# A change to a kernel

A Trainium2 kernel in raw Bass. Each change is traced through the code before it is run; then its result is given, and at the end why.

## The inputs

From the reference program:

~~~python
kernel_name = 'mk_xattn_ffn_d1_seqx_r4_d99a1c'
~~~

The reference program's inputs, by name, type and shape:

~~~text
x: float32 [2, 1024, 256]
ctx_1024: float32 [2, 154, 256]
mask_BxSxS2_bk0: bool [2, 1024, 154]
L0_xattn_Wq: float32 [256, 256]
L0_xattn_Wkv: float32 [256, 512]
L0_xattn_Wproj: float32 [256, 256]
L0_xattn_bproj: float32 [256]
L0_ffn_router_w: float32 [8, 256]
L0_ffn_w1: float32 [8, 256, 1024]
L0_ffn_b1: float32 [8, 1024]
L0_ffn_w2: float32 [8, 1024, 256]
L0_ffn_b2: float32 [8, 256]
~~~

## The kernel

This version passes the check below. Parts that the changes do not touch are left out, as marked.

~~~python
from contextlib import ExitStack
import concourse.bass as bass
from concourse import mybir
F32 = mybir.dt.float32
F32R = mybir.dt.float32r
BF16 = mybir.dt.bfloat16
I32 = mybir.dt.int32
U8 = mybir.dt.uint8
ALU = mybir.AluOpType
ACT = mybir.ActivationFunctionType
AX_X = mybir.AxisListType.X
P = 128
NEG = -1.0e30
EPS = 1e-5
HEADS = 16
STAGES = [
# ... lines 17 to 23 stand in the diff
    def __init__(self, engine, semaphore):
        self.engine, self.semaphore, self.n = engine, semaphore, 0
    def up(self, instruction):
        instruction.then_inc(self.semaphore, 1)
        self.n += 1
    def settle(self):
        self.engine.wait_ge(self.semaphore, self.n)
def small_jobs(tiles):
    jobs = []
    for stage, c in STAGES:
# ... lines 34 to 41 left out
        if stage == "small":
            jobs += [(("rT",), "act"), (("b1T",), "act")]
        if stage == "mix":
            if c:
                jobs += route_jobs(c - 1, tiles)
            if c < 3:
                jobs += [(("max", c + 1), "act")]
        if stage == "fold":
            jobs += [(("fold", c, t), "dve") for t in range(tiles)]
        if stage == "route":
            jobs += route_jobs(c, tiles)
        if stage == "assign":
            jobs += [(("cum",), "dve"), (("slots",), "dve")]
    return jobs
def route_jobs(c, tiles):
    return [(("nT", c, t), "act") for t in range(tiles)] + [(("logits", c), "dve")]
def build(nc, x, ctx, mask, wq, wkv, wproj, bproj, router, w1, b1, w2, b2, out):
    B, N, D = x.shape
    M = ctx.shape[1]
    H = HEADS
    DH = D // H
    E, _, F = w1.shape
    KC = D // P
    HH = H // KC
    G = H // 2
    CH = 512
    NCH = B * N // CH
    PER_B = N // CH
    TT = CH // P
    T = B * N // P
    MR = M - P
    RP = 32
    MP = P + RP
    UN = 10
    AU = 5
    CAP = max(-(-3 * B * N // (2 * E)), 1)
    JT = CAP // P
    J = E * JT
    FC = F // P
# ... lines 81 to 87 stand in the diff
    x_t = x.rearrange("b (t p) d -> p (b t) d", p=P)
    mask_t = mask.rearrange("b (t p) m -> p (b t) m", p=P)
    out_rows = out.rearrange("b n d -> (b n) d")
    out_t = out.rearrange("b (t p) d -> p (b t) d", p=P)
    rows = nc.dram_tensor("rows", [NTOK, ROW], F32, kind="Internal").ap()
    rows_t = rows.rearrange("(t p) d -> p t d", p=P)
    q_dram = nc.dram_tensor("q_dram", [2, 2, D, CH], F32, kind="Internal").ap()
    m_dram = nc.dram_tensor("m_dram", [2, H, CH], F32, kind="Internal").ap()
    k_dram = nc.dram_tensor("k_dram", [B, 2, D, MP], F32, kind="Internal").ap()
    jobs = small_jobs(TT)
    job_at = {name: n for n, (name, _) in enumerate(jobs)}
    with ExitStack() as stack:
        def make(scope):
            def sb(name, shape, dt=F32):
                return scope.enter_context(nc.sbuf_tensor(name, shape, dt))
            return sb
        sb = make(stack)
        def sem(name):
            return stack.enter_context(nc.semaphore(name))
        bank = [stack.enter_context(nc.psum_tensor(f"bank{i}", [P, 512], F32)) for i in range(8)]
        a_bank, st_bank, o_bank, z_bank, small_bank = bank[0:2], bank[2:4], bank[4], bank[5], bank[6:8]
        t_bank, y_bank, h_bank = bank[0:2], bank[2:4], bank[4:8]
        ident = sb("ident", [P, P])
        xr = sb("xr", [P, T, ROW])
        b1T = sb("b1T", [P, E * FC])
        tok = sb("tok", [P, J])
# ... lines 114 to 123 stand in the diff
        wq_sb = sa("wq_sb", [P, KC, D])
        wkv_sb = sa("wkv_sb", [P, KC, 2 * D])
        wp_sb = sa("wp_sb", [P, KC, D])
        bp_sb = sa("bp_sb", [P, D])
        r_sb = sa("r_sb", [E, D])
        rT = sa("rT", [P, KC, E])
        b1_sb = sa("b1_sb", [E * FC, P])
        headsel = sa("headsel", [P, HH])
        pairsel = sa("pairsel", [P, 2, P])
        z_main = sa("z_main", [P, 2, RP])
        z_rest = sa("z_rest", [P, 2, RP])
        neghalf = sa("neghalf", [P, TT])
        lane = sa("lane", [P, P])
        part = sa("part", [P, 1])
        tileno = sa("tileno", [P, T, J])
        first = sa("first", [P, TT, E])
        ebase = sa("ebase", [P, T, E])
        ctx_sb = sa("ctx_sb", [P, B, 2, D])
# ... lines 142 to 150 stand in the diff
        negm = sa("negm", [P, T, P + 4 * RP], BF16)
        maskT = [sa(f"maskT{i}", [P, 2, CH], BF16) for i in range(2)]
        stats = sa("stats", [P, TT, 6])
        mv = sa("mv", [P, TT, 2])
        var = sa("var", [P, TT])
        rstd = sa("rstd", [P, TT])
        var2 = sa("var2", [P, TT])
        xn = sa("xn", [P, TT, D])
# ... lines 159 to 170 stand in the diff
        xn2T = sa("xn2T", [P, TT, KC, P])
        lg = sa("lg", [P, TT, E])
        lmax = sa("lmax", [P, TT])
        below = sa("below", [P, TT, E])
        lex = sa("lex", [P, TT, E])
        lsum = sa("lsum", [P, TT])
        rank = sa("rank", [P, TT, E])
        best = sa("best", [P, TT])
# ... lines 179 to 184 stand in the diff
        pslot = sa("pslot", [P, T])
        spare = negm[:, :, :].rearrange("p t m -> p (t m)")
        psel = spare[:, 0:T * P].rearrange("p (t m) -> p t m", t=T)
        what = spare[:, T * P:T * (P + 3 * J)].rearrange("p (t c j) -> p t c j", t=T, c=3)
# ... lines 189 to 201 stand in the diff
        l_ks = [sem(f"l_ks{b}") for b in range(B)]
        l_qs = [sem(f"l_qs{i}") for i in range(2)]
        l_max = [sem(f"l_max{i}") for i in range(2)]
        l_qd, l_kd, l_md = sem("l_qd"), sem("l_kd"), sem("l_md")
        l_rows, l_out, l_b2 = sem("l_rows"), sem("l_out"), sem("l_b2")
        l_w = [sem(f"l_w{s}") for s in range(2)]
        l_gather = [sem(f"l_gather{s}") for s in range(2)]
        l_store = [sem(f"l_store{j}") for j in range(JT)]
        pool_step, dve_step = sem("pool_step"), sem("dve_step")
        consts_made, mask_made, xn_made, rstd_made, xb_made, zeros_made = (
            sem("consts_made"), sem("mask_made"), sem("xn_made"), sem("rstd_made"), sem("xb_made"), sem("zeros_made"))
        small_full, small_act, small_dve = sem("small_full"), sem("small_act"), sem("small_dve")
        scan_full, scan_read = sem("scan_full"), sem("scan_read")
        st_full, exp_done, pv_done, att_made = sem("st_full"), sem("exp_done"), sem("pv_done"), sem("att_made")
        stats_made, qhi_made, qlo_made, khi_made, kdhi_made, klo_made = (
            sem("stats_made"), sem("qhi_made"), sem("qlo_made"), sem("khi_made"), sem("kdhi_made"), sem("klo_made"))
        v_made, sel_made, max_made, x1_made, xn2_made = sem("v_made"), sem("sel_made"), sem("max_made"), sem("x1_made"), sem("xn2_made")
# ... lines 219 to 224 stand in the diff
        def pv_batch_of(u):
            return min(u // 4, 2)
        def act_count(name):
            return sum(who == "act" for _, who in jobs[:job_at[name] + 1])
        def dve_count(name):
# ... lines 230 to 234 left out
        def _(sp):
            def load_x(c):
                sp.dma_start(xr[:, c * TT:(c + 1) * TT, 0:D], x_t[:, c * TT:(c + 1) * TT, :]).then_inc(l_x[c], 16)
            def keys(b):
# ... lines 239 to 244 left out
                for blk, part_ in enumerate((0, 0, 1)):
                    src = k_dram[b, part_].rearrange("(g a r) m -> a r g m", a=2, r=DH)
                    for a in range(2):
                        to = slice(32 * blk + DH * a, 32 * blk + DH * (a + 1))
                        sp.dma_start(ks_main[b][to, :, a, :].bitcast(F32), src[a, :, :, 0:P]).then_inc(l_ks[b], 16)
                        for odd in range(2):
                            c0 = 2 * RP * odd + RP * a
                            sp.dma_start(ks_rest[b][to, odd:G:2, c0:c0 + RP].bitcast(F32),
                                         src[a, :, odd:G:2, P:MP]).then_inc(l_ks[b], 16)
            def proj(c):
# ... lines 255 to 260 left out
                if c >= 2:
                    sp.wait_ge(st_full, 2 * UN * (c - 1))
                sp.wait_ge(l_qd, 32 * (c + 1))
                for blk, part_ in enumerate((0, 1, 0)):
                    sp.dma_start(qs[c % 2][32 * blk:32 * blk + 32, :, :].bitcast(F32),
                                 q_dram[c % 2, part_].rearrange("(g r) n -> r g n", r=32)).then_inc(l_qs[c % 2], 16)
            def maxima(c):
# ... lines 268 to 270 left out
                if c >= 2:
                    sp.wait_ge(st_full, 2 * UN * (c - 1))
# ... lines 273 to 276 left out
                sp.dma_start(qs[c % 2][96:98, :, :].bitcast(F32), m_dram[c % 2].rearrange("(g a) n -> a g n", a=2)).then_inc(l_max[c % 2], 16)
            def store_rows(c):
                sp.wait_ge(gate_made, c + 1)
                sl = slice(c * TT, (c + 1) * TT)
                sp.dma_start(rows_t[:, sl, :], xr[:, sl, :]).then_inc(l_rows, 16)
                sp.dma_start(out_t[:, sl, :], xr[:, sl, 0:D]).then_inc(l_out, 16)
            def load_expert(e, s):
                e_ = bass.ds(e, 1) if not isinstance(e, int) else slice(e, e + 1)
                sp.dma_start(w1_sb[s][:, :, :], w1[e_].rearrange("e (k p) f -> p (e k) f", p=P)).then_inc(l_w[s], 16)
                sp.dma_start(w2_sb[s][:, :, :], w2[e_].rearrange("e (k p) d -> p (e k) d", p=P)).then_inc(l_w[s], 16)
# ... lines 287 to 289 left out
            sp.dma_start(ctx_sb[0:MR, :, 1, :], ctx[:, P:M, :].rearrange("b p d -> p b d")).then_inc(l_ctx, 16)
# ... lines 291 to 299 left out
            load_expert(0, 0)
            for stage, c in STAGES:
# ... lines 302 to 304 left out
                    proj(c)
                if stage == "scan":
                    maxima(c)
                if stage == "mix":
                    if c:
# ... lines 310 to 323 stand in the diff
            steps = Count(pool, pool_step)
            p = nc.gpsimd
            def make_consts():
                steps.up(p.memset(ident[:, :], 0.0))
                steps.up(p.memset(neghalf[:, :], -0.5))
                steps.settle()
                steps.up(p.affine_select(out=ident[:, :], in_=ident[:, :], compare_op=ALU.not_equal, fill=1.0,
                                         base=0, pattern=[[-1, P]], channel_multiplier=1))
                steps.up(p.memset(ctxT[:, :, M:MP], 0.0))
                steps.up(p.memset(headsel[:, :], 1.0))
                steps.settle()
                steps.up(p.affine_select(out=headsel[:, :], in_=headsel[:, :], compare_op=ALU.is_ge, fill=0.0,
                                         base=0, pattern=[[-DH, HH]], channel_multiplier=1))
                steps.settle()
                steps.up(p.affine_select(out=headsel[:, :], in_=headsel[:, :], compare_op=ALU.is_ge, fill=0.0,
                                         base=DH - 1, pattern=[[DH, HH]], channel_multiplier=-1))
                steps.up(p.tensor_copy(identb[:, :], ident[:, :]))
                steps.settle()
                p.memset(var2[:, :], 0.0).then_inc(consts_made, 1)
            def make_more_consts():
                steps.up(p.memset(negm[:, :, P:], 0.0))
                steps.settle()
                make_mask(0)
                steps.up(p.memset(onesb[:, :], 1.0))
                steps.up(p.memset(pairsel[:, :, :], 1.0))
                steps.settle()
                steps.up(p.affine_select(out=trib[:, :], in_=onesb[:, :], compare_op=ALU.is_ge, fill=0.0,
# ... lines 351 to 353 left out
                steps.settle()
                for t in (z_main, z_rest):
                    steps.up(p.memset(t[:, :, :], 0.0))
                for i in range(2):
                    steps.settle()
                    steps.up(p.memset(qs[i][96:P, :, :].bitcast(F32), 0.0))
                steps.settle()
                for a in range(2):
                    steps.up(p.memset(z_main[:, a, DH * a:DH * a + DH], 1.0))
                for i in range(4):
                    steps.settle()
                    steps.up(p.memset(z_rest[32 * i:32 * i + MR + 1, i // 2, DH * (i % 2):DH * (i % 2) + DH], 1.0))
                steps.settle()
                p.memset(var2[:, :], 0.0).then_inc(consts_made, 1)
            def make_late_consts():
# ... lines 369 to 372 left out
                steps.up(p.iota(tileno[:, :, :], pattern=[[1, T], [0, J]], base=0, channel_multiplier=0,
# ... lines 374 to 376 left out
                steps.up(p.iota(ebase[:, :, :], pattern=[[0, T], [JT, E]], base=0, channel_multiplier=0,
                                allow_small_or_imprecise_dtypes=True))
                steps.up(p.memset(xr[:, :, D + 2:ROW], 0.0))
                steps.settle()
                p.memset(var2[:, :], 0.0).then_inc(consts_made, 1)
            def make_mask(c):
                sl = slice(c * TT, (c + 1) * TT)
# ... lines 384 to 386 left out
                for i in range(4):
                    ins = p.tensor_scalar(negm[:, sl, P + RP * i:P + RP * i + MR], mask_sb[:, sl, P:M], NEG, None, ALU.mult)
                ins.then_inc(mask_made, 1)
            def norm(c):
                pool.wait_ge(stats_made, c + 1)
                steps.up(p.tensor_scalar(var[:, :], mv[:, :, 1], EPS, None, ALU.add))
                steps.settle()
                steps.up(p.tensor_tensor(rstd[:, :], var[:, :], neghalf[:, :], ALU.pow))
                steps.settle()
                if c:
                    pool.wait_ge(small_full, job_at[("xT", c - 1, KC - 1)] + 1)
                for t in range(TT):
                    ins = p.tensor_scalar(xn[:, t, :], xr[:, c * TT + t, 0:D], mv[:, t, 0:1], rstd[:, t:t + 1],
                                          ALU.subtract, ALU.mult)
# ... lines 401 to 408 left out
                for cc in {0: [], 1: [0, 1], 2: [2], 3: [3]}[c]:
                    pool.wait_ge(xn_made, cc + 1)
                    for t in range(cc * TT, (cc + 1) * TT):
                        ins = p.tensor_tensor(xr[:, t, 0:D], xr[:, t, 0:D], bp_sb[:, :], ALU.add)
                    ins.then_inc(xb_made, 1)
            def fold(c):
                sl = slice(c * TT, (c + 1) * TT)
                pool.wait_ge(x1_made, c + 1)
                steps.up(p.tensor_scalar(var2[:, :], xr[:, sl, D + 1], EPS, None, ALU.add))
                steps.settle()
                p.tensor_tensor(xr[:, sl, D + 1], var2[:, :], neghalf[:, :], ALU.pow).then_inc(rstd_made, 1)
            make_consts()
            for stage, c in STAGES:
# ... lines 422 to 425 left out
                if stage == "fold":
                    fold(c)
            pool.wait_ge(tok_made, 1)
            pool.wait_ge(l_rows, 16 * NCH)
            def gather(e):
                if e >= 2:
                    pool.wait_ge(l_gather[e % 2], 16 * JT * (e // 2))
                for j in range(JT * e, JT * (e + 1)):
# ... lines 434 to 437 left out
            pool.wait_ge(l_out, 16 * NCH)
            for e in range(E):
                if e + 2 < E:
                    gather(e + 2)
                for j in range(JT):
                    pool.wait_ge(y_made, JT * (e + 1) + j + 1)
                    p.indirect_dma_start(out_rows, bass.IndirectOffsetOnAxis(ap=tok_store[:, JT * e + j:JT * e + j + 1], axis=0),
                                         xg[:, JT * e + j, 0:D], None, bounds_check=NTOK - 1, oob_is_err=False).then_inc(l_store[j], 16)
# ... lines 446 to 448 left out
        def _(pe):
            mm, tr = nc.tensor.matmul, nc.tensor.transpose
# ... lines 451 to 505 left out
            def scan(c, i):
# ... lines 507 to 516 left out
                if u < 4:
                    half, h4 = divmod(u, 2)
                    m_ = negm[:, c * TT + t, 0:P].unsqueeze(1).to_broadcast([P, 4, P])
                    mm(ps[:, :], identb[:, :], m_, start=True, stop=False)
                    ins = mm(ps[:, :], q_hi[:, half, tok_], kd_hi[:, half, 4 * h4:4 * h4 + 4, 0:P], start=False, stop=True)
                else:
                    m_ = negm[:, c * TT + t, P:MP].unsqueeze(1).to_broadcast([P, H, RP])
                    mm(ps[:, :], identb[:, :], m_, start=True, stop=False)
                    for half in range(KC):
                        ins = mm(ps[:, half * HH * RP:(half + 1) * HH * RP], q_hi[:, half, tok_],
                                 kd_hi[:, half, :, P:MP], start=False, stop=(half == KC - 1))
                ins.then_inc(scan_full, 1)
            def maxima(c):
                pe.wait_ge(max_made, c + 1)
                ps = open_small(("max", c))
                for t in range(TT):
                    ins = tr(ps[0:H, t * P:(t + 1) * P], mxx[:, t, :], ident[:, :])
                ins.then_inc(small_full, 1)
            def scores(c, i):
                b, n = c // PER_B, 2 * UN * c + i
                half, u = divmod(i, UN)
# ... lines 538 to 550 left out
                mm(ps[:, :], identb[:, :], maskT[c % 2][:, 0 if a is not None else 1, :], start=True, stop=False)
                if a is not None:
                    g = half * (G // KC) + pair
                    ins = mm(ps[:, :], ks_main[b][:, g, a, :], qs[c % 2][:, g, :], start=False, stop=True)
                else:
                    for k in range(2):
                        g = half * (G // KC) + 2 * pair + k
                        ins = mm(ps[:, :], ks_rest[b][:, g, :], qs[c % 2][:, g, :], start=False, stop=(k == 1))
                ins.then_inc(st_full, 1)
            def values(c, half, batch):
                b, hf = c // PER_B, 2 * c + half
                pe.wait_ge(exp_done, UN * hf + (4, 8, 10)[batch])
# ... lines 563 to 567 left out
                for ps, main, rest in ((o_bank, v_main[b], v_rest[b]), (z_bank, None, None)):
                    for pair in range(G // KC):
                        rows_ = ps[32 * pair:32 * pair + 32, :]
                        if batch < 2:
                            h = half * HH + 2 * pair + batch
                            w = z_main[:, batch, :] if main is None else main[:, h, :]
                            ins = mm(rows_, w, pt[:, (UN * hf + 4 * batch + pair) % UN, :], start=(batch == 0), stop=False,
                                     skip_group_check=True)
                        else:
                            r = pair // 2
                            w = z_rest[:, pair % 2, :] if rest is None else rest[:, half * 2 + r, pair % 2, :]
                            ins = mm(rows_, w, pt[:, (UN * hf + 8 + r) % UN, :], start=False, stop=True, skip_group_check=True)
                ins.then_inc(pv_done, 1)
            def route(c):
# ... lines 582 to 589 left out
                for t in range(TT):
                    for k in range(KC):
                        ins = mm(ps[:, t * E:(t + 1) * E], xn2T[:, t, k, :], rT[:, k, :], start=(k == 0), stop=(k == KC - 1))
                ins.then_inc(small_full, 1)
            def mix(c):
                late = {(0, 0): 5, (0, 1): 9, (0, 2): 11, (1, 0): 15, (1, 1): 19}
                for i in range(2 * UN):
                    scores(c, i)
                    if c < NCH - 1:
                        scan(c + 1, i)
                    if c and i == ROUTE_AT:
                        route(c - 1)
# ... lines 602 to 605 left out
                if c < NCH - 1:
                    maxima(c + 1)
            def fold(c):
# ... lines 609 to 611 left out
                for t in range(TT):
                    ps = open_small(("fold", c, t))
                    for k in range(KC):
                        ins = mm(ps[:, 0:D], att[:, k, t * P:(t + 1) * P], wp_sb[:, k, :], start=(k == 0), stop=(k == KC - 1))
                    ins.then_inc(small_full, 1)
            def turn_small():
# ... lines 618 to 622 left out
                ps = open_small(("b1T",))
                tr(ps[:, 0:E * FC], b1_sb[:, :], ident[0:E * FC, 0:E * FC]).then_inc(small_full, 1)
            def assign():
                pe.wait_ge(onehot_made, NCH)
                ps = open_small(("cum",))
                all_ = onehot[:, :, :].rearrange("p t e -> p (t e)")
                mm(ps[:, 0:T * E], trib[:, :], all_, start=True, stop=False, skip_group_check=True)
# ... lines 630 to 635 stand in the diff
                for t in range(T):
                    ins = mm(ps[:, 0:3 * J], psel[:, t, :], what[:, t, :, :].rearrange("p c j -> p (c j)"),
                             start=(t == 0), stop=(t == T - 1))
                ins.then_inc(small_full, 1)
            for stage, c in STAGES:
# ... lines 641 to 652 left out
                if stage == "mix":
                    mix(c)
                if stage == "fold":
                    fold(c)
                if stage == "route":
                    route(c)
                if stage == "assign":
                    assign()
            def turn(e, s):
# ... lines 662 to 692 stand in the diff
                expert(it, 1, False)
            expert(E // 2 - 1, 0, False)
            expert(E // 2 - 1, 1, True)
        @block.scalar
        def _(act):
# ... lines 698 to 701 left out
            def proj(c):
                if c:
                    act.wait_ge(small_full, job_at[("q", c - 1, KC - 1)] + 1)
                for k in range(KC):
                    ps = full(("xT", c, k))
                    a.activation(xT[:, k, :], ps[:, :], ACT.Copy).then_inc(small_act, 1)
                for half in range(KC):
# ... lines 709 to 713 left out
                    a.activation(q_hi[:, half, :], ps[:, :], ACT.Copy).then_inc(qhi_made, 1)
            def keys(b):
# ... lines 716 to 718 left out
                a.activation(ctxT[:, :, 0:M], ps[:, 0:KC * MP].rearrange("p (k m) -> p k m", k=KC)[:, :, 0:M],
                             ACT.Copy).then_inc(small_act, 1)
                for half in range(KC):
# ... lines 722 to 725 left out
                    a.activation(k_hi[:, half, :], ps[:, 0:MP], ACT.Copy).then_inc(khi_made, 1)
            def turn_mask(c):
                ps = full(("maskT", c))
                if c >= 2:
                    act.wait_ge(st_full, 2 * UN * (c - 1))
                a.activation(maskT[c % 2][:, :, :].rearrange("p r n -> p (r n)"), ps[:, :].bitcast(BF16), ACT.Copy).then_inc(small_act, 1)
            def maxima(c):
# ... lines 733 to 735 left out
                a.activation(nmT[:, :], ps[0:H, :], ACT.Copy, scale=-1.0).then_inc(small_act, 1)
            def exponentials(c, i):
                n = 2 * UN * c + i
                hf, u = divmod(n, UN)
                act.wait_ge(st_full, n + 1)
                if hf:
                    act.wait_ge(pv_done, 3 * (hf - 1) + pv_batch_of(u) + 1)
                a.activation(pt[:, n % UN, :], st_bank[n % 2][:, :], ACT.Exp, scale=SCALE).then_inc(exp_done, 1)
            def route(c):
                for t in range(TT):
# ... lines 746 to 748 left out
                    a.activation(xn2T[:, t, :, :].rearrange("p k n -> p (k n)"), ps[:, 0:D], ACT.Copy).then_inc(small_act, 1)
                act.wait_ge(below_made, c + 1)
                a.activation(lex[:, :, :], below[:, :, :], ACT.Exp).then_inc(lex_made, 1)
            for stage, c in STAGES:
# ... lines 753 to 760 left out
                if stage == "small":
                    ps = full(("rT",))
                    a.activation(rT[:, :, :].rearrange("p k e -> p (k e)"), ps[:, 0:KC * E], ACT.Copy).then_inc(small_act, 1)
                    ps = full(("b1T",))
                    a.activation(b1T[:, :], ps[:, 0:E * FC], ACT.Copy).then_inc(small_act, 1)
                if stage == "mix":
                    for i in range(2 * UN):
                        exponentials(c, i)
                        if c and i == ROUTE_AT:
# ... lines 770 to 775 stand in the diff
                for j in range(JT):
# ... lines 777 to 794 stand in the diff
                expert(it, 1, False)
            expert(E // 2 - 1, 0, False)
            expert(E // 2 - 1, 1, True)
        @block.vector
        def _(dve):
# ... lines 800 to 804 left out
            def zeros():
                for t in v_main + v_rest:
                    steps.up(v.memset(t[:], 0.0))
                for t in ks_main + ks_rest:
                    ins = v.memset(t[:].bitcast(F32), 0.0)
                    steps.up(ins)
                steps.settle()
                dve.engine_nop().then_inc(zeros_made, 1)
            def norm(c):
# ... lines 814 to 818 left out
                steps.settle()
# ... lines 820 to 824 left out
            def proj(c):
                for half in range(KC):
# ... lines 827 to 830 left out
                    v.tensor_tensor(q_lo[:, half, :], ps[:, :], q_hi[:, half, :].bitcast(F32), ALU.subtract).then_inc(qlo_made, 1)
                    dve.wait_ge(qlo_made, KC * c + half + 1)
                    dve.engine_nop().then_inc(small_dve, 1)
            def keys(b):
                for half in range(KC):
# ... lines 836 to 839 left out
                    v.tensor_tensor(k_lo[:, half, :], ps[:, 0:MP], k_hi[:, half, :].bitcast(F32), ALU.subtract).then_inc(klo_made, 1)
# ... lines 841 to 846 left out
                    v.tensor_tensor(kd_hi[:, half], k_hi[:, half, :].bitcast(F32).unsqueeze(1).to_broadcast([P, HH, MP]),
                                    headsel[:, :].unsqueeze(2).to_broadcast([P, HH, MP]), ALU.mult).then_inc(kdhi_made, 1)
                ps = full(("v", b))
                to = v_main[b][:, :, :].rearrange("p (g a) c -> p g a c", a=2)
                src = ps[:, 0:D].rearrange("p (g a d) -> p g a d", a=2, d=DH)
                v.tensor_copy(to[:, :, 0, 0:DH], src[:, :, 0, :])
                v.tensor_copy(to[:, :, 1, DH:2 * DH], src[:, :, 1, :]).then_inc(small_dve, 1)
                ps = full(("vr", b))
                src = ps[0:RP, 0:D].rearrange("p (r i d) -> p r i d", i=4, d=DH)
                for i in range(4):
                    ins = v.tensor_copy(v_rest[b][32 * i:32 * i + 32, :, i // 2, DH * (i % 2):DH * (i % 2) + DH], src[:, :, i, :])
# ... lines 858 to 862 left out
            def selectors(b):
                dve.wait_ge(consts_made, 2)
                for g in range(G):
                    steps.up(v.tensor_copy(ks_main[b][96:P, g, :, :], pairsel[96:P, :, :]))
                    c0 = 2 * RP * (g % 2)
                    steps.up(v.tensor_copy(ks_rest[b][96:P, g, c0:c0 + 2 * RP].rearrange("p (a m) -> p a m", a=2),
                                           pairsel[96:P, :, 0:RP]))
                steps.settle()
                dve.engine_nop().then_inc(sel_made, 1)
            def scan(c, i):
# ... lines 873 to 880 left out
                else:
                    v.tensor_reduce(mxr[:, t, :], a_bank[n % 2][:, :].rearrange("p (h m) -> p h m", h=H),
# ... lines 883 to 888 left out
            def divide(c, half):
                hf = 2 * c + half
                dve.wait_ge(pv_done, 3 * hf + 3)
                if half == 0 and c:
                    dve.wait_ge(small_full, job_at[("fold", c - 1, TT - 1)] + 1)
# ... lines 894 to 896 left out
                steps.settle()
                v.tensor_tensor(att[:, half, :], o_bank[:, :], rz[:, :], ALU.mult).then_inc(att_made, 1)
            def fold(c):
                dve.wait_ge(xb_made, c + 1)
                for t in range(TT):
                    ps = full(("fold", c, t))
                    tt = c * TT + t
                    v.tensor_tensor(xr[:, tt, 0:D], ps[:, 0:D], xr[:, tt, 0:D], ALU.add).then_inc(small_dve, 1)
                dve.wait_ge(small_dve, dve_count(("fold", c, TT - 1)))
                for t in range(TT):
                    steps.up(v.bn_stats(stats[:, t, :], xr[:, c * TT + t, 0:D]))
                steps.settle()
# ... lines 909 to 911 left out
            def route(c):
                sl = slice(c * TT, (c + 1) * TT)
                dve.wait_ge(rstd_made, c + 1)
                for t in range(TT):
                    tt = c * TT + t
                    if tt >= 2:
                        last = ("nT", (tt - 2) // TT, (tt - 2) % TT)
                        dve.wait_ge(small_full, job_at[last] + 1)
                    v.tensor_scalar(xn2[:, t % 2, :], xr[:, tt, 0:D], xr[:, tt, D:D + 1], xr[:, tt, D + 1:D + 2],
                                    ALU.subtract, ALU.mult).then_inc(xn2_made, 1)
# ... lines 922 to 928 left out
                steps.settle()
                v.tensor_tensor(below[:, :, :], lg[:, :, :], lmax[:, :].unsqueeze(2).to_broadcast([P, TT, E]),
                                ALU.subtract).then_inc(below_made, 1)
# ... lines 932 to 934 left out
                steps.up(v.scalar_tensor_tensor(out=rank[:, :, :], in0=below[:, :, :], scalar=0.0, in1=first[:, :, :],
                                                op0=ALU.is_ge, op1=ALU.mult))
                steps.settle()
                steps.up(v.tensor_reduce(best[:, :], rank[:, :, :], AX_X, ALU.max))
                steps.settle()
                v.tensor_tensor(onehot[:, sl, :], rank[:, :, :], best[:, :].unsqueeze(2).to_broadcast([P, TT, E]),
                                ALU.is_equal).then_inc(onehot_made, 1)
                dve.wait_ge(lex_made, c + 1)
                steps.up(v.tensor_reduce(lsum[:, :], lex[:, :, :], AX_X, ALU.add))
                steps.settle()
                v.reciprocal(xr[:, sl, D + 2], lsum[:, :]).then_inc(gate_made, 1)
# ... lines 946 to 951 stand in the diff
                dve.wait_ge(small_dve, dve_count(("cum",)))
                steps.settle()
                steps.up(v.tensor_reduce(pos[:, :], cum[:, :, :], AX_X, ALU.add))
                steps.up(v.tensor_reduce(jslot[:, :], ebs[:, :, :], AX_X, ALU.add))
                steps.settle()
                for m in range(1, JT + 1):
                    steps.up(v.tensor_scalar(over[:, :, m - 1], pos[:, :], float(m * P), None, ALU.is_ge))
                steps.settle()
                for m in range(1, JT + 1):
                    steps.up(v.tensor_tensor(jslot[:, :], jslot[:, :], over[:, :, m - 1], ALU.add))
                    steps.up(v.scalar_tensor_tensor(out=pos[:, :], in0=over[:, :, m - 1], scalar=-float(P) if m < JT else float(NTOK),
                                                    in1=pos[:, :], op0=ALU.mult, op1=ALU.add))
                    steps.settle()
                steps.up(v.tensor_tensor(psel[:, :, :], lane[:, :].unsqueeze(1).to_broadcast([P, T, P]),
                                         pos[:, :].unsqueeze(2).to_broadcast([P, T, P]), ALU.is_equal))
                steps.up(v.tensor_tensor(jsel[:, :, :], lane[:, 0:J].unsqueeze(1).to_broadcast([P, T, J]),
                                         jslot[:, :].unsqueeze(2).to_broadcast([P, T, J]), ALU.is_equal))
                steps.settle()
# ... lines 970 to 972 left out
                steps.settle()
# ... lines 974 to 977 left out
                steps.up(v.scalar_tensor_tensor(out=tok[:, :], in0=slots[:, 1, :], scalar=float(P), in1=slots[:, 0, :],
                                                op0=ALU.mult, op1=ALU.add))
                steps.settle()
                steps.up(v.scalar_tensor_tensor(out=tokfar[:, :], in0=slots[:, 2, :], scalar=-FAR, in1=tok[:, :],
                                                op0=ALU.mult, op1=ALU.add))
                steps.settle()
                steps.up(v.tensor_scalar(tok_store[:, :], tokfar[:, :], FAR, None, ALU.add))
# ... lines 985 to 990 stand in the diff
                if stage == "proj":
                    proj(c)
                if stage == "keys":
                    keys(c)
# ... lines 995 to 1001 left out
                if stage == "mix":
                    for i in range(2 * UN):
                        if c < NCH - 1:
                            scan(c + 1, i)
                        if c and i == ROUTE_AT:
                            route(c - 1)
                        if i == 11:
                            divide(c, 0)
                    if c < NCH - 1:
                        maxima(c + 1)
                    divide(c, 1)
                if stage == "fold":
# ... lines 1014 to 1019 stand in the diff
                return t[:, bass.ds(e * JT + j, 1), :] if not isinstance(e, int) else t[:, e * JT + j:e * JT + j + 1, :]
# ... lines 1021 to 1026 stand in the diff
                    r = at(xg, e, j)
# ... lines 1028 to 1037 stand in the diff
                    b2_e = b2_sb[:, bass.ds(e, 1), :] if not isinstance(e, int) else b2_sb[:, e:e + 1, :]
                    v.tensor_tensor(y1[:, j, :], y_bank[(JT * s + j) % 2][:, 0:D], b2_e[:, 0, :], ALU.add).then_inc(y_read, 1)
                    dve.wait_ge(y_read, e * JT + (j + 3))
# ... lines 1041 to 1049 stand in the diff
                expert(it, 1, False)
            expert(E // 2 - 1, 0, False)
            expert(E // 2 - 1, 1, True)
_INS = ['x', 'ctx_1024', 'mask_BxSxS2_bk0', 'L0_xattn_Wq', 'L0_xattn_Wkv', 'L0_xattn_Wproj', 'L0_xattn_bproj',
        'L0_ffn_router_w', 'L0_ffn_w1', 'L0_ffn_b1', 'L0_ffn_w2', 'L0_ffn_b2']
_OUTS = [((2, 1024, 256), 'float32')]
def kernel(**inputs):
# ... lines 1057 to 1062 left out
    for name in _INS:
        a = _np.ascontiguousarray(inputs[name])
        arrays[f"in_{name}_dram"] = a
        args.append(nc.dram_tensor(f"in_{name}_dram", a.shape, _mybir.dt.from_np(a.dtype), kind="ExternalInput").ap())
    for i, (shape, dtype) in enumerate(_OUTS):
        dt = _mybir.dt.from_np(_np.dtype(dtype))
        args.append(nc.dram_tensor(f"out_{i}_dram", shape, dt, kind="ExternalOutput").ap())
# ... lines 1070 to 1072 left out
~~~

## The check

Each version is built for the chip and then run in the instruction-level simulator with its race detector on. The run must end, and the outputs must be finite and agree with the reference within bounds. A version can fail by a data race, a semaphore race, a deadlock, NaN or inf, wrong values, a read of memory that it has not written, or a refusal by the build. The simulator fills memory that was never written with NaN and refuses most reads of bytes that still belong to an earlier tile.

## Change 1, to the kernel above

~~~diff
--- before.py
+++ after.py
@@ -17,7 +17,7 @@
     ("norm", 0), ("proj", 0), ("keys", 0), ("mask", 0), ("norm", 1), ("scan", 0), ("proj", 1), ("mask", 1), ("small", 0),
     ("norm", 2), ("mix", 0), ("keys", 1), ("proj", 2), ("mask", 2), ("norm", 3), ("fold", 0),
     ("mix", 1), ("proj", 3), ("mask", 3), ("fold", 1),
-    ("mix", 2), ("fold", 2), ("mix", 3), ("fold", 3), ("route", 3), ("assign", 0),
+    ("mix", 2), ("fold", 2), ("mix", 3), ("split", 0), ("fold", 3), ("route", 3), ("assign", 0),
 ]
 ROUTE_AT = 8
 class Count:
@@ -81,7 +81,7 @@
     ROW = D + 4
     NTOK = B * N
     SCALE = float(DH) ** -0.5
-    assert D == 256 and NCH == 4 and 0 < MR < RP and CAP % P == 0 and E % 2 == 0 and H * DH == D
+    assert JT == 3 and D == 256 and NCH == 4 and 0 < MR < RP and CAP % P == 0 and E % 2 == 0 and H * DH == D
     KS_DMAS = 16 * 3 * 2 * 3
     QS_DMAS = 16 * 3
     FAR = float(2 * NTOK)
@@ -114,10 +114,16 @@
         tokfar = sb("tokfar", [P, J])
         tok_store = sb("tok_store", [P, J], I32)
         tok_load = sb("tok_load", [P, J], I32)
+        more = sb("more", [1, E], I32)
         w1_sb = [sb("w1_sb0", [P, KC, F])]
         w2_sb = [sb("w2_sb0", [P, FC, D])]
         attention = ExitStack()
         sa = make(attention)
+        qs = [sa(f"qs{i}", [P, G, CH], F32R) for i in range(2)]
+        ks_main = [sa(f"ks_main{b}", [P, G, 2, P], F32R) for b in range(B)]
+        ks_rest = [sa(f"ks_rest{b}", [P, G, P], F32R) for b in range(B)]
+        kd_hi = sa("kd_hi", [P, KC, HH, MP], F32R)
+        pt = sa("pt", [P, UN, CH])
         identb = sa("identb", [P, P], BF16)
         onesb = sa("onesb", [P, P], BF16)
         trib = sa("trib", [P, P], BF16)
@@ -142,9 +148,6 @@
         ctxT = sa("ctxT", [P, KC, MP])
         k_hi = sa("k_hi", [P, KC, MP], F32R)
         k_lo = sa("k_lo", [P, KC, MP], F32R)
-        kd_hi = sa("kd_hi", [P, KC, HH, MP], F32R)
-        ks_main = [sa(f"ks_main{b}", [P, G, 2, P], F32R) for b in range(B)]
-        ks_rest = [sa(f"ks_rest{b}", [P, G, P], F32R) for b in range(B)]
         v_main = [sa(f"v_main{b}", [P, H, RP]) for b in range(B)]
         v_rest = [sa(f"v_rest{b}", [P, H // 4, 2, RP]) for b in range(B)]
         mask_sb = sa("mask_sb", [P, T, M], U8)
@@ -159,12 +162,10 @@
         xT = sa("xT", [P, KC, CH])
         q_hi = sa("q_hi", [P, KC, CH], F32R)
         q_lo = sa("q_lo", [P, KC, CH], F32R)
-        qs = [sa(f"qs{i}", [P, G, CH], F32R) for i in range(2)]
         mx = sa("mx", [P, TT, H])
         mxr = sa("mxr", [P, TT, H])
         mxx = sa("mxx", [P, TT, H])
         nmT = sa("nmT", [H, CH], F32R)
-        pt = sa("pt", [P, UN, CH])
         rz = sa("rz", [P, CH])
         att = sa("att", [P, KC, CH])
         xn2 = sa("xn2", [P, 2, D])
@@ -179,6 +180,7 @@
         onehot = sa("onehot", [P, T, E], BF16)
         cum = sa("cum", [P, T, E])
         ebs = sa("ebs", [P, T, E])
+        past = sa("past", [1, E])
         pos = sa("pos", [P, T])
         jslot = sa("jslot", [P, T])
         over = sa("over", [P, T, JT])
@@ -189,13 +191,23 @@
         jsel = spare[:, T * (P + 3 * J):T * (P + 4 * J)].rearrange("p (t j) -> p t j", t=T)
         slots = sa("slots", [P, 3, J])
         attention.close()
-        w1_sb.append(sb("w1_sb1", [P, KC, F]))
-        w2_sb.append(sb("w2_sb1", [P, FC, D]))
+        w1_hi, w1_lo, w2_hi, w2_lo = [], [], [], []
+        for s_ in range(2):
+            w1_hi.append(sb(f"w1_hi{s_}", [P, KC, F], F32R))
+            w1_lo.append(sb(f"w1_lo{s_}", [P, KC, F], F32R))
+            w2_hi.append(sb(f"w2_hi{s_}", [P, FC, D], F32R))
+            w2_lo.append(sb(f"w2_lo{s_}", [P, FC, D], F32R))
+            if s_ == 0:
+                w1_sb.append(sb("w1_sb1", [P, KC, F]))
+                w2_sb.append(sb("w2_sb1", [P, FC, D]))
         xg = sb("xg", [P, J, ROW])
         b2_sb = sb("b2_sb", [P, E, D])
         gn = sb("gn", [P, 2, JT, D])
-        gT = sb("gT", [P, 2, KC, CAP])
-        hT = sb("hT", [P, FC, CAP])
+        gT_hi = sb("gT_hi", [P, 2, KC, CAP], F32R)
+        gT_lo = sb("gT_lo", [P, 2, KC, CAP], F32R)
+        h32 = sb("h32", [P, 2, CAP])
+        h_hi = sb("h_hi", [P, FC, CAP], F32R)
+        h_lo = sb("h_lo", [P, FC, CAP], F32R)
         y1 = sb("y1", [P, JT, D])
         l_x = [sem(f"l_x{c}") for c in range(NCH)]
         l_ctx, l_wq, l_mask, l_small = sem("l_ctx"), sem("l_wq"), sem("l_mask"), sem("l_small")
@@ -219,6 +231,8 @@
         below_made, lex_made, gate_made, onehot_made, what_made, tok_made = (
             sem("below_made"), sem("lex_made"), sem("gate_made"), sem("onehot_made"), sem("what_made"), sem("tok_made"))
         gn_made, t_full, gT_made = sem("gn_made"), sem("t_full"), sem("gT_made")
+        w1hi_made, w1lo_made, w2hi_made, w2lo_made, hlo_made, gTlo_made = (
+            sem("w1hi_made"), sem("w1lo_made"), sem("w2hi_made"), sem("w2lo_made"), sem("hlo_made"), sem("gTlo_made"))
         h_full, h_made, y_full, y_read, y_made = sem("h_full"), sem("h_made"), sem("y_full"), sem("y_read"), sem("y_made")
         def unit_of(u):
             return (u // 4, u % 4) if u < 8 else (None, u - 8)
@@ -310,14 +324,18 @@
                         store_rows(c - 1)
                     if c < NCH - 1:
                         maxima(c + 1)
+                if stage == "split":
+                    sp.wait_ge(st_full, 2 * UN * NCH)
+                    sp.wait_ge(pv_done, 3 * 2 * NCH)
+                    load_expert(1, 1)
                 if stage == "route":
                     store_rows(c)
             sp.wait_ge(tok_made, 1)
             sp.dma_start(b2_sb[:, :, :], b2.rearrange("(a e) d -> a e d", a=1).to_broadcast([P, E, D])).then_inc(l_b2, 16)
-            load_expert(1, 1)
             with sp.Fori(1, E // 2) as it:
                 for s in range(2):
-                    sp.wait_ge(y_full, it * (2 * JT) + (s - 1) * JT)
+                    sp.wait_ge(w1lo_made, it * 2 + (s - 1))
+                    sp.wait_ge(w2lo_made, it * 2 + (s - 1))
                     load_expert(it * 2 + s, s)
         @block.gpsimd
         def _(pool):
@@ -630,6 +648,9 @@
                 for t in range(T - 1):
                     ins = mm(ps[:, (t + 1) * E:T * E], onesb[:, :], onehot[:, t, :].unsqueeze(1).to_broadcast([P, T - 1 - t, E]),
                              start=False, stop=(t == T - 2), skip_group_check=True)
+                for t in range(T):
+                    ins = mm(ps[:, T * E:(T + 1) * E], onesb[:, :], onehot[:, t, :], start=False, stop=(t == T - 1),
+                             skip_group_check=True)
                 ins.then_inc(small_full, 1)
                 pe.wait_ge(what_made, 1)
                 ps = open_small(("slots",))
@@ -662,31 +683,56 @@
                 for j in range(JT):
                     if j == 0:
                         pe.wait_ge(gn_made, e + 1)
-                    pe.wait_ge(gT_made, JT * e + j + 1)
+                    pe.wait_ge(gTlo_made, JT * e + j + 1)
                     ps = t_bank[(JT * s + j) % 2]
                     for k in range(KC):
                         ins = tr(ps[:, k * P:(k + 1) * P], gn[:, s, j, k * P:(k + 1) * P], ident[:, :])
                     ins.then_inc(t_full, 1)
+            def hidden(it, s, f, width):
+                ps = h_bank[f % 4]
+                chunk = slice(f * P, (f + 1) * P)
+                n = 0
+                for w_, g_ in ((w1_hi, gT_hi), (w1_hi, gT_lo), (w1_lo, gT_hi)):
+                    for k in range(KC):
+                        ins = mm(ps[:, 0:width], w_[s][:, k, chunk], g_[:, s, k, 0:width], start=(n == 0), stop=(n == 3 * KC - 1))
+                        n += 1
+                ins.then_inc(h_full, 1)
+            def result(s, j):
+                ps = y_bank[(JT * s + j) % 2]
+                tile_ = slice(j * P, (j + 1) * P)
+                n = 0
+                for f in range(FC):
+                    for h_, w_ in ((h_hi, w2_hi), (h_hi, w2_lo), (h_lo, w2_hi)):
+                        ins = mm(ps[:, 0:D], h_[:, f, tile_], w_[s][:, f, :], start=(n == 0), stop=(n == 3 * FC - 1))
+                        n += 1
+                ins.then_inc(y_full, 1)
             def expert(it, s, last):
                 e = it * 2 + s
-                pe.wait_ge(l_w[s], it * 32 + 32)
-                pe.wait_ge(gT_made, e * JT + (JT + 2))
-                for f in range(FC):
-                    pe.wait_ge(h_made, e * FC + (f + 1))
-                    ps = h_bank[f % 4]
-                    for k in range(KC):
-                        ins = mm(ps[:, 0:CAP], w1_sb[s][:, k, f * P:(f + 1) * P], gT[:, s, k, :], start=(k == 0), stop=(k == KC - 1))
-                    ins.then_inc(h_full, 1)
+                e1 = slice(e, e + 1) if isinstance(e, int) else bass.ds(e, 1)
+                tiles = pe.value_load(more[0:1, e1], min_val=0, max_val=JT - 1)
+                pe.wait_ge(gTlo_made, e * JT + (JT + 2))
+                pe.wait_ge(w1lo_made, e + 1)
+                with pe.If(tiles > JT - 2):
+                    for f in range(FC):
+                        pe.wait_ge(h_made, e * FC + (f + 1))
+                        hidden(it, s, f, CAP)
+                with pe.Else():
+                    for f in range(FC):
+                        pe.wait_ge(h_made, e * FC + (f + 1))
+                        hidden(it, s, f, CAP - P)
                 if not last:
                     turn(e + 1, 1 - s)
-                for j in range(JT):
-                    if j == 0:
-                        pe.wait_ge(h_made, e * FC + (FC + 4))
+                pe.wait_ge(hlo_made, e * FC + (FC + 2))
+                pe.wait_ge(w2lo_made, e + 1)
+                pe.wait_ge(y_read, e * JT + 1)
+                result(s, 0)
+                for j in range(1, JT):
                     pe.wait_ge(y_read, e * JT + (j + 1))
-                    ps = y_bank[(JT * s + j) % 2]
-                    for f in range(FC):
-                        ins = mm(ps[:, 0:D], hT[:, f, j * P:(j + 1) * P], w2_sb[s][:, f, :], start=(f == 0), stop=(f == FC - 1))
-                    ins.then_inc(y_full, 1)
+                    with pe.If(tiles > j - 1):
+                        result(s, j)
+                    with pe.Else():
+                        pe.nop().then_inc(y_full, 1)
+            pe.wait_ge(tok_made, 1)
             turn(0, 0)
             with pe.Fori(0, E // 2 - 1) as it:
                 expert(it, 0, False)
@@ -770,6 +816,12 @@
                             route(c - 1)
                     if c < NCH - 1:
                         maxima(c + 1)
+                if stage == "split":
+                    act.wait_ge(l_w[0], 32)
+                    act.wait_ge(st_full, 2 * UN * NCH)
+                    act.wait_ge(pv_done, 3 * 2 * NCH)
+                    a.activation(w1_hi[0][:, :, :], w1_sb[0][:, :, :], ACT.Copy).then_inc(w1hi_made, 1)
+                    a.activation(w2_hi[0][:, :, :], w2_sb[0][:, :, :], ACT.Copy).then_inc(w2hi_made, 1)
                 if stage == "route":
                     route(c)
             def turned(e, s):
@@ -777,18 +829,29 @@
                     act.wait_ge(t_full, JT * e + j + 1)
                     if j == 0 and not (isinstance(e, int) and e == 0):
                         act.wait_ge(h_full, e * FC)
-                    a.activation(gT[:, s, :, j * P:(j + 1) * P], t_bank[(JT * s + j) % 2][:, 0:D].rearrange("p (k n) -> p k n", k=KC),
+                    a.activation(gT_hi[:, s, :, j * P:(j + 1) * P], t_bank[(JT * s + j) % 2][:, 0:D].rearrange("p (k n) -> p k n", k=KC),
                                  ACT.Copy).then_inc(gT_made, 1)
             def expert(it, s, last):
                 e = it * 2 + s
                 for f in range(FC):
                     act.wait_ge(h_full, e * FC + (f + 1))
-                    a.activation(hT[:, f, :], h_bank[f % 4][:, 0:CAP], ACT.Gelu, bias=b1T[:, bass.ds(e * FC + f, 1)]
-                                 if not isinstance(e, int) else b1T[:, e * FC + f:e * FC + f + 1]).then_inc(h_made, 1)
+                    act.wait_ge(hlo_made, e * FC + (f + 1))
+                    b_ = b1T[:, bass.ds(e * FC + f, 1)] if not isinstance(e, int) else b1T[:, e * FC + f:e * FC + f + 1]
+                    a.activation(h32[:, f % 2, :], h_bank[f % 4][:, 0:CAP], ACT.Gelu, bias=b_)
+                    a.activation(h_hi[:, f, :], h_bank[f % 4][:, 0:CAP], ACT.Gelu, bias=b_).then_inc(h_made, 1)
+                    if f == 3 and not last:
+                        high(it, s)
                 if not last:
                     turned(e + 1, 1 - s)
+            def high(it, s):
+                nxt = 1 - s
+                e = it * 2 + (s + 1)
+                act.wait_ge(l_w[nxt], (it + s) * 32 + 32)
+                act.wait_ge(y_full, e * JT - JT)
+                a.activation(w1_hi[nxt][:, :, :], w1_sb[nxt][:, :, :], ACT.Copy).then_inc(w1hi_made, 1)
+                a.activation(w2_hi[nxt][:, :, :], w2_sb[nxt][:, :, :], ACT.Copy).then_inc(w2hi_made, 1)
             act.sem_inc(h_made, 4)
-            act.sem_inc(gT_made, 2)
+            act.wait_ge(tok_made, 1)
             turned(0, 0)
             with act.Fori(0, E // 2 - 1) as it:
                 expert(it, 0, False)
@@ -946,6 +1009,10 @@
             def assign():
                 ps = full(("cum",))
                 dve.wait_ge(onehot_made, NCH)
+                steps.up(v.tensor_scalar(past[:, :], ps[0:1, T * E:(T + 1) * E], float(P + 1), None, ALU.is_ge))
+                steps.settle()
+                steps.up(v.scalar_tensor_tensor(out=more[:, :], in0=ps[0:1, T * E:(T + 1) * E], scalar=float(2 * P + 1),
+                                                in1=past[:, :], op0=ALU.is_ge, op1=ALU.add))
                 v.tensor_tensor(cum[:, :, :], ps[:, 0:T * E].rearrange("p (t e) -> p t e", e=E), onehot[:, :, :],
                                 ALU.mult).then_inc(small_dve, 1)
                 steps.up(v.tensor_tensor(ebs[:, :, :], ebase[:, :, :], onehot[:, :, :], ALU.mult))
@@ -985,6 +1052,12 @@
                 steps.up(v.tensor_scalar(tok_load[:, :], tokfar[:, :], FAR, float(NTOK - 1), ALU.add, ALU.min))
                 steps.settle()
                 dve.engine_nop().then_inc(tok_made, 1)
+            def low1(s, n):
+                dve.wait_ge(w1hi_made, n)
+                v.tensor_tensor(w1_lo[s][:, :, :], w1_sb[s][:, :, :], w1_hi[s][:, :, :].bitcast(F32), ALU.subtract).then_inc(w1lo_made, 1)
+            def low2(s, n):
+                dve.wait_ge(w2hi_made, n)
+                v.tensor_tensor(w2_lo[s][:, :, :], w2_sb[s][:, :, :], w2_hi[s][:, :, :].bitcast(F32), ALU.subtract).then_inc(w2lo_made, 1)
             for stage, c in STAGES:
                 if stage == "norm":
                     norm(c)
@@ -1014,6 +1087,9 @@
                     fold(c)
                 if stage == "route":
                     route(c)
+                if stage == "split":
+                    low1(0, 1)
+                    low2(0, 1)
                 if stage == "assign":
                     assign()
             def at(t, e, j):
@@ -1021,6 +1097,8 @@
             def normalise(e, s, uses):
                 for j in range(JT):
                     if j == 0:
+                        if isinstance(e, int) and e == 0:
+                            dve.wait_ge(tok_made, 1)
                         dve.wait_ge(l_gather[s], uses * (16 * JT))
                         if not (isinstance(e, int) and e == 0):
                             dve.wait_ge(t_full, e * JT)
@@ -1028,10 +1106,23 @@
                     ins = v.tensor_scalar(gn[:, s, j, :], r[:, 0, 0:D], r[:, 0, D:D + 1], r[:, 0, D + 1:D + 2],
                                           ALU.subtract, ALU.mult)
                 ins.then_inc(gn_made, 1)
+            def turned(e, s):
+                for j in range(JT):
+                    dve.wait_ge(gT_made, JT * e + j + 1)
+                    v.tensor_tensor(gT_lo[:, s, :, j * P:(j + 1) * P],
+                                    t_bank[(JT * s + j) % 2][:, 0:D].rearrange("p (k n) -> p k n", k=KC),
+                                    gT_hi[:, s, :, j * P:(j + 1) * P].bitcast(F32), ALU.subtract).then_inc(gTlo_made, 1)
             def expert(it, s, last):
                 e = it * 2 + s
                 if not last:
                     normalise(e + 1, 1 - s, it + (1 + s))
+                for f in range(FC):
+                    dve.wait_ge(h_made, e * FC + (f + 5))
+                    v.tensor_tensor(h_lo[:, f, :], h32[:, f % 2, :], h_hi[:, f, :].bitcast(F32), ALU.subtract).then_inc(hlo_made, 1)
+                    if f == 5 and not last:
+                        low1(1 - s, e + 2)
+                if not last:
+                    turned(e + 1, 1 - s)
                 for j in range(JT):
                     dve.wait_ge(y_full, e * JT + (j + 1))
                     dve.wait_ge(y_made, e * JT + (j + 1))
@@ -1041,9 +1132,14 @@
                     r = at(xg, e, j)
                     v.scalar_tensor_tensor(out=r[:, 0, 0:D], in0=y1[:, j, :], scalar=r[:, 0, D + 2:D + 3], in1=r[:, 0, 0:D],
                                            op0=ALU.mult, op1=ALU.add).then_inc(y_made, 1)
+                    if j == 0 and not last:
+                        low2(1 - s, e + 2)
             dve.sem_inc(y_read, 2)
             dve.sem_inc(y_made, JT)
+            dve.sem_inc(hlo_made, 2)
+            dve.sem_inc(gTlo_made, 2)
             normalise(0, 0, 1)
+            turned(0, 0)
             dve.wait_ge(l_b2, 16)
             with dve.Fori(0, E // 2 - 1) as it:
                 expert(it, 0, False)
~~~

### Trace

1. Hunks in order.
 - STAGES gains ("split", 0) after mix 3; the assert gains JT == 3, so CAP is 384, E is 8 and J is 24.
 - `more` is added; qs, ks_main, ks_rest, kd_hi and pt move to the front of the attention region; `past` is added.
 - hi/lo weights, gT_hi/gT_lo, h32, h_hi and h_lo replace the old tail; six semaphores are added.
 - SP loads expert 1 in "split"; later loads wait on w1lo_made and w2lo_made.
 - PE: count columns 128:136 of the cum bank; hi/lo products; If/Else on `tiles`; a nop that increments y_full.
 - ACT: split copies, h32, `high`. DVE: past/more, low1/low2, `turned`, h_lo, three sem_incs.

2. Does "split" overwrite live attention data? With F = 1024 (FC = 8, consistent with `f == 5` and the b1_sb partition limit), each weight copy is 8192 bytes. The region front is qs 32768, ks_main 16384, ks_rest 8192, kd_hi 10240, pt 20480: 88064 bytes in all. The four slot-0 hi/lo buffers fill 0..32768, exactly qs; w1_sb1 and w2_sb1 fill 32768..49152, exactly ks_main. ACT and SP both wait `st_full, 2 * UN * NCH` = 80 and pv_done 24, after every read by scores. DVE follows w1hi_made. The slot-1 copies end at 81920 and are written only after tok_made. Closed by the st_full wait.

3. Space. New tail: 81920 + xg 24960 + b2 8192 + gn 6144 + gT 12288 + h32 3072 + h 24576 + y1 3072 = 164224; the persistent front is about 34200. Near 198500 against about 212992 usable: fits.

4. Count columns. The first cum matmul has start=True and writes columns 0..127; the Trainium skill (PSUM) says it clears the bits of the whole bank, so the first write to 128:136 overwrites and the next 15 add. All 136 columns fit. `past` is 1 from 129, `more` adds 1 from 257, giving 0, 1 or 2, within max_val 2. Each DVE instruction has one PSUM input. `more` is settled before tok_made, and PE waits tok_made before value_load. Sound.

5. Loads. Expert 2 (it=1, s=0) waits w1lo_made >= 1, expert 3 waits 2, expert 7 waits 6: the low half of the slot's previous expert has been taken, and the high half precedes it. `high` waits l_w: for s=0, it*32+32; for s=1, (it+1)*32+32. Both match the slot's load count.

6. t_bank. hand run: transposition n waits gTlo_made >= n+1 with 2 added at the start, so n-2 has been read by ACT, then DVE. Banks alternate with n. For expert 0: n=0 and 1 go at once, n=2 waits for one real subtraction. For e=7, n=21 waits 22, that is 20 real. Closed.

7. h32. ACT waits hlo_made >= e*FC+f+1, with offset 2: f-2 is consumed. DVE waits h_made e*FC+f+5, with offset 4: f is made. h_bank reuse waits for f-4. The next expert's h_hi is written after h_full of that expert, whose matmul follows the earlier results on PE, and matmuls complete in order. Closed.

8. With tiles < 2, hidden writes 256 columns while ACT reads 384. Columns 256..383 hold old bank data from attention or an earlier expert; old mask values near -1e30 are finite. They feed only result tile 2, which is skipped then. The skipped tile's rows go through tok_store, whose far indices are out of bounds, so nothing reaches the output.

9. Cycles. At expert e, ACT `high` needs y_full >= 3e, results of e-1, and the load of e+1, which needs lows counted to e; both precede. PE result(e) needs w2lo_made e+1, made in DVE's expert e-1 (or in split for 0). PE turn(e+1) precedes result(e), and ACT/DVE `turned` need hidden(e) and turn(e+1), not result(e). No cycle appears.

10. The skipped result: `with pe.Else(): pe.nop().then_inc(y_full, 1)`. Can this increment overtake the preceding matmul's? Only `pe.wait_ge(y_read, e * JT + (j + 1))` stands in front. y_read starts at 2. For e=0, j=1: wait y_read >= 2, met at once. If more[0] is 0, the nop comes directly after the 24 matmuls of result(s, 0), whose last one carries the first y_full increment. The Trainium skill (PSUM) says a nop is a sequencer instruction, and the sequencer waits only for dispatch of earlier instructions, so its increment can fire while the matmul is in flight. DVE's `dve.wait_ge(y_full, e * JT + (j + 1))`, value 1, can then be met by the nop.

11. Does a case with tiles = 1 have a closing wait? At e=0, j=2 the wait is y_read >= 3, one real read, of tile 0. result(s, 1) is not covered. Its increment and the nop's compete for y_full = 2, which DVE takes as leave to read y_bank[1] while PE may still be writing it. In a middle expert, e=4, j=2 waits y_read 15, that is 13 real reads, up to tile 12 only; tile 13 is open likewise. No PE wait on y_full stands before the nop. ACT's `act.wait_ge(y_full, e * JT - JT)` uses the same count; an early nop at tile 2 could let it overwrite w2_hi with a result still reading that slot.

12. Is the Else branch taken? 2048 tokens over 8 experts, if each goes to one expert, average 256, and tile 2 is skipped at 256 or below; unless all counts are exact ties broken upward, which the total forbids (eight counts of at least 257 exceed 2048). Ties in onehot aside, at least one expert takes the nop.

13. Weighing. Memory reuse, accumulation bits, buffer counts and cycles close. The nop's increment of y_full is unordered with the matmul increment before it, and DVE and ACT waits can be met by either; the PSUM overlap would follow from that. The If may carry ordering of its own that the lines do not show, which leaves room for a pass. Forecast: a semaphore race on y_full.

Verdict before the run: it fails with a semaphore race (chance of passing: 36 in 100).

### Result

The version failed with a semaphore race.

~~~text
SemaphoreRace: DVE (I-4212) waits for semaphore $172 y_full >= 2, which can be met by PE (I-1971) (incremented it to 2) and also by PE (I-2005) (incremented it to 3): on hardware the wait may pass after either.
~~~

## Trying a fix

Step 11 names it. For expert 0, DVE I-4212 is the j=1 wait for y_full >= 2; PE I-1971 is tile 1's increment, and PE I-2005 (to 3) is likely tile 2's `pe.nop()`. Each nop needs a PE wait on the increments before it.

~~~diff
--- before.py
+++ after.py
@@ -732,4 +732,5 @@
                         result(s, j)
                     with pe.Else():
+                        pe.wait_ge(y_full, e * JT + j)
                         pe.nop().then_inc(y_full, 1)
             pe.wait_ge(tok_made, 1)
~~~

Before the nop of tile j, exactly e * JT + j increments have been issued, all by PE, so the wait cannot deadlock. The nop's increment then follows every one that an earlier DVE or ACT wait counts, in both skipped tiles and all experts. A later matmul follows the nop in the queue. The remaining risk is a hidden fault: the stale columns 256 to 383, or the order that the checker sees between a nop and the next matmul. Chance of passing: 77 in 100.

The patched version passed the check.

The patched version passed, though it was not run on a chip. The message does not print which branch a PE number names, but the patch adds a wait only in the Else branch, so its pass bears out that a nop's increment was in the race. The increment to 3 belongs to tile 2; if tile 2 were computed, tile 1 would be too, and their matmuls complete in order, so I-2005 is the nop. The patch cures the fault. It gives up issuing PE's later work behind a result still in flight at a skipped tile. "needs a PE wait" on the earlier increments is too narrow: an increment on a drain would also follow those matmuls, and an increment ordered after the DVE wait itself would be safe too.

## Why change 1 failed

The rule is the one of the Trainium skill (PSUM): an increment attached to the matmul fires on its completion, while one on a trailing nop needs only the dispatch of what came before. Earlier, every y_full increment sat on a matmul, and matmuls complete in program order.

A chip could be harmed: DVE could read y_bank[1] while PE writes it, a bank collision by that page, or read stale values.

The trace in hindsight. The forecast was right; steps 10 and 11 decided it.

Step 11 is false in "could let it overwrite w2_hi with a result still reading that slot". In `high`, during expert e, the wait comes to 3e. Experts 0 to e-1 give exactly 3e increments, and `result` of expert e follows hlo_made counts that need `high` to be over. So 3e needs every matmul increment as well as the nops'. Step 13's "DVE and ACT waits can be met by either" fails for ACT alike.

Step 1 miscounts DVE's "three sem_incs": the diff adds two, on hlo_made and gTlo_made; nothing later rests on it.

The first result settles step 13's doubt that the If "may carry ordering of its own": none satisfied the checker. The patched version's pass bears out that the other closures hold in the simulator.

To carry over. When a nop raises a semaphore that earlier instructions of its engine also raise, as in a skipped branch, check whether that earlier work can still be in flight. If it can, put the increment on a drain (for matmuls, as here), make the nop wait for the earlier increments, or order it after the waits that count them.
